# A change to a kernel

A Trainium2 kernel in raw Bass for eight cores. Each change is traced through the code before it is run; then its result is given, and at the end why.

## The inputs

From the reference program:

~~~python
kernel_name = 'mk_sandwich_d1_jaxref_1024_4a10fc'
def setup_inputs(seed: int = 0):
    np.random.seed(seed)
    _w = jnp.asarray
    def _L0_attn_setup():
        import jax, jax.numpy as jnp
        import numpy as np
        B, S, HID = (4, 1024, 1024)
        H, D = (16, 64)
        NEG_INF = -10000000000.0
        def rope_alternate(inputs, position, min_timescale=1.0, max_timescale=10000.0):
            d = inputs.shape[-1]
            half = d // 2
            fraction = 2.0 * jnp.arange(half, dtype=jnp.float32) / d
            timescale = min_timescale * (max_timescale / min_timescale) ** fraction
            sinusoid = position[:, :, None, None] / timescale
            sin, cos = (jnp.sin(sinusoid), jnp.cos(sinusoid))
            first, second = jnp.split(inputs, 2, axis=-1)
            return jnp.concatenate([(first * cos - second * sin).astype(inputs.dtype), (second * cos + first * sin).astype(inputs.dtype)], axis=-1)
        key = jax.random.key(seed)
        k1, k2, k3 = jax.random.split(key, 3)
        x = jax.random.normal(k1, (B, S, HID), dtype=jnp.float32)
        wqkv = jax.random.normal(k2, (HID, 3 * H * D), dtype=jnp.float32) * (1.0 / np.sqrt(HID))
        wo = jax.random.normal(k3, (H * D, HID), dtype=jnp.float32) * (1.0 / np.sqrt(H * D))
        return {'x': x, 'wqkv': wqkv, 'wo': wo}
    _L0_attn_in = _L0_attn_setup()
    def _L0_ffn_setup():
        import jax, jax.numpy as jnp
        import numpy as np
        HIDDEN = 1024
        INNER = 4096
        def _weight_quant(w):
            scale = 1.0 / jnp.clip(jnp.mean(jnp.abs(w)), 1e-05)
            wq = jnp.clip(jnp.round(w * scale), -1.0, 1.0) / scale
            return w + jax.lax.stop_gradient(wq - w)
        def _act_quant(x):
            scale = 127.0 / jnp.clip(jnp.max(jnp.abs(x), axis=-1, keepdims=True), 1e-05)
            xq = jnp.clip(jnp.round(x * scale), -128.0, 127.0) / scale
            return x + jax.lax.stop_gradient(xq - x)
        def _bitlinear(x, w):
            return jnp.einsum('bsi,oi->bso', _act_quant(x), _weight_quant(w))
        key = jax.random.key(seed)
        k0, k1, k2, k3 = jax.random.split(key, 4)
        x = jax.random.normal(k0, (4, 2048, HIDDEN), dtype=jnp.float32)
        w_gate = jax.random.normal(k1, (INNER, HIDDEN), dtype=jnp.float32) / np.sqrt(HIDDEN)
        w_up = jax.random.normal(k2, (INNER, HIDDEN), dtype=jnp.float32) / np.sqrt(HIDDEN)
        w_down = jax.random.normal(k3, (HIDDEN, INNER), dtype=jnp.float32) / np.sqrt(INNER)
        return {'x': x, 'w_gate': w_gate, 'w_up': w_up, 'w_down': w_down}
    _L0_ffn_in = _L0_ffn_setup()
    _d = {
        "L0_attn_x": _L0_attn_in["x"],
        "L0_attn_wqkv": _L0_attn_in["wqkv"],
        "L0_attn_wo": _L0_attn_in["wo"],
        "L0_ffn_w_gate": _L0_ffn_in["w_gate"],
        "L0_ffn_w_up": _L0_ffn_in["w_up"],
        "L0_ffn_w_down": _L0_ffn_in["w_down"],
    }
    _x0 = _d["L0_attn_x"]
    _d["L0_attn_x"] = jax.random.normal(jax.random.fold_in(jax.random.key(seed), 1), (4, 4096, 1024), dtype=_x0.dtype)
    del _x0
    return _d
~~~

## The kernel

This version passes the check below. Parts that the changes do not touch are left out, as marked.

~~~python
import numpy as np
import ml_dtypes
from contextlib import ExitStack
import concourse.bass as bass
import concourse.mybir as mybir
from concourse.bass_utils import run_bass_kernel_spmd
F32 = mybir.dt.float32
BF16 = mybir.dt.bfloat16
FP8 = mybir.dt.float8e4
AF = mybir.ActivationFunctionType
ALU = mybir.AluOpType
AX = mybir.AxisListType.X
B, S, DM, H, DH, INNER = 4, 4096, 1024, 16, 64, 4096
NT = 2048
NKB = S // 128
EPS = 1e-5
MAGIC = 12582912.0
PI = 3.14159274
C1 = 6.28125
C2 = 0.0019353071795864769
MASKED = -8e10
NCH = 8
NWT = 48
NWA = 24
NWB = 4 * (NWT - NWA)
FIRST = [(kind, j) for kind in "KVQ" for j in range(4)]
LATER = [(kind, j) for j in range(4) for kind in "KV"] + [("Q", j) for j in range(4)]
def units(c):
    return LATER if c else FIRST
def slot_of(c, kind, j):
    return units(c).index((kind, j)) % 3 * 1024
def before_unit(c, i):
    cc, ii = (c, i - 3) if i >= 3 else (c - 1, i + 9)
    if cc < 0:
        return None, 0
    kind, j = units(cc)[ii]
    return kind, 4 * cc + j + 1
M_ORDER = []
for h_ in range(H):
    for s_ in range(4):
        chunks = [(h_, 4 * s_ + j, c) for j in range(4)
                  for c in range((4 * s_ + j) // 2 + 1)]
        late = [(h_, s_ - 1, None)] if s_ else [(h_ - 1, 3, None)] if h_ else []
        M_ORDER += chunks[:4] + late + chunks[4:]
M_ORDER += [(H - 1, 3, None)]
NM = len(M_ORDER) // H
NG = 40
NB = 2 * NG
def rows_at(h, s_):
    return M_ORDER.index((h, s_, None)) + 1
def blocks_at(h):
    return M_ORDER.index((h, 0, 0)) if h < H else len(M_ORDER)
def key_block(u):
    h, r = divmod(u, NB)
    s_ = 0 if r < 8 else 1 if r < 24 else 2 if r < 48 else 3
    return h, s_, r - 4 * s_ * (s_ + 1)
COST = [0.0]
for u_ in range(NB):
    s_, kb_ = key_block(u_)[1:]
    COST.append(COST[-1] + (2.0 if kb_ < 8 * s_ else 2.25 - (kb_ // 2 - 4 * s_) / 2))
def maxima_at(u):
    h, s_, kb = key_block(u)
    if h == 0 and s_ < 3:
        a, b, r0, k = rows_at(0, s_), rows_at(0, s_ + 1), 4 * s_ * (s_ + 1), 8 * s_ + 8
    elif h == 0:
        a, b, r0, k = rows_at(0, 3), blocks_at(2), 48, 32
    else:
        a, b, r0, k = blocks_at(h + 1), blocks_at(h + 2), 0, NB
    done = (COST[u % NB] - COST[r0]) / (COST[r0 + k] - COST[r0])
    return a + int((b - a) * done)
def build_nc():
    nc = bass.Bass("TRN2", target_bir_lowering=False)
    es = ExitStack()
    x_h = nc.dram_tensor("xp", [S, DM], F32, kind="ExternalInput")
    wk_h = nc.dram_tensor("wk", [DM, DM], F32, kind="ExternalInput")
    wq_h = nc.dram_tensor("wq", [DM, DM], F32, kind="ExternalInput")
    wv_h = nc.dram_tensor("wv", [DM, DM], F32, kind="ExternalInput")
    wo_h = nc.dram_tensor("wo", [DM, DM], F32, kind="ExternalInput")
    wg_h = nc.dram_tensor("wgt", [DM, INNER], F32, kind="ExternalInput")
    wu_h = nc.dram_tensor("wut", [DM, INNER], F32, kind="ExternalInput")
    wd_h = nc.dram_tensor("wdt", [INNER, DM], F32, kind="ExternalInput")
    mask_h = nc.dram_tensor("masks", [128, 512], BF16, kind="ExternalInput")
    pos_h = nc.dram_tensor("pos", [128, 1024], F32, kind="ExternalInput")
    frac_h = nc.dram_tensor("frac", [128, 1], F32, kind="ExternalInput")
    idn_h = nc.dram_tensor("ident", [128, 128], BF16, kind="ExternalInput")
    zero_h = nc.dram_tensor("zeros", [2, NT], BF16, kind="ExternalInput")
    out_h = nc.dram_tensor("out", [NT, DM], F32, kind="ExternalOutput")
    kt_h = nc.dram_tensor("kt", [8 * 128, S], BF16, kind="Internal")
    qt_h = nc.dram_tensor("qt", [8 * 128, NT], BF16, kind="Internal")
    val_h = nc.dram_tensor("v", [128, NKB * 1040], BF16, kind="Internal")
    ls_h = nc.dram_tensor("ls", [H, NT], F32, kind="Internal")
    rl_h = nc.dram_tensor("rl", [H, NT], F32, kind="Internal")
    ws_h = nc.dram_tensor("ws", [128, 3], F32, kind="Internal")
    ctx_h = nc.dram_tensor("ctx", [128, 8 * NT], BF16, kind="Internal")
    w_in = [wg_h, wu_h, wd_h]
    esP = ExitStack()
    pj = esP.enter_context(nc.psum_tensor("pj", [128, 3072], F32))
    tp = [esP.enter_context(nc.psum_tensor("tp%d" % i, [128, 1024], BF16))
          for i in range(2)]
    esP.close()
    esP = ExitStack()
    sp = esP.enter_context(nc.psum_tensor("sp", [128, 1536], F32))
    acc = esP.enter_context(nc.psum_tensor("acc", [128, 1024], F32))
    mp = [esP.enter_context(nc.psum_tensor("mp%d" % i, [128, 512], F32))
          for i in range(3)]
    esP.close()
    esP = ExitStack()
    esP.enter_context(nc.psum_tensor("sp_acc", [128, 2560], F32))
    mt = [esP.enter_context(nc.psum_tensor("mt%d" % i, [128, 1024], BF16))
          for i in range(3)]
    esP.close()
    lp = es.enter_context(nc.psum_tensor("lp", [128, 2048], F32))
    cp = es.enter_context(nc.psum_tensor("cp", [128, 1024], F32))
    dp = es.enter_context(nc.psum_tensor("dp", [128, 1024], F32))
    def sbuf(stack, name, shape, dt):
        return stack.enter_context(nc.sbuf_tensor(name, shape, dt))
    idn = sbuf(es, "idn", [128, 128], BF16)
    msk = sbuf(es, "msk", [128, 512], BF16)
    wsum = sbuf(es, "wsum", [128, NWA + NWB], F32)
    wpt = sbuf(es, "wpt", [128, 4], F32)
    wal = sbuf(es, "wal", [128, 3 * 128], F32)
    wtot = sbuf(es, "wtot", [128, 4], F32)
    wsc = sbuf(es, "wsc", [128, 4], F32)
    wm = sbuf(es, "wm", [128, 4], F32)
    wm127 = sbuf(es, "wm127", [128, 4], F32)
    cc = sbuf(es, "cc", [128, 2], F32)
    esW = ExitStack()
    wt = sbuf(esW, "wt", [128, 2 * 2048], F32)
    esW.close()
    woS = sbuf(es, "woS", [128, 8 * 1024], BF16)
    esA = ExitStack()
    wvS = sbuf(esA, "wvS", [128, 8 * 1024], BF16)
    xin = sbuf(esA, "xin", [128, 4 * 1024], F32)
    xn = sbuf(esA, "xn", [128, 4 * 1024], BF16)
    xnT = sbuf(esA, "xnT", [128, 2 * 4096], BF16)
    cosT = sbuf(esA, "cosT", [128, S], F32)
    sinT = sbuf(esA, "sinT", [128, S], F32)
    t1 = sbuf(esA, "t1", [128, 1024], F32)
    t2 = sbuf(esA, "t2", [128, 1024], F32)
    pos = sbuf(esA, "pos_s", [128, 1024], F32)
    ang = sbuf(esA, "ang", [128, 2 * 1024], F32)
    trn = sbuf(esA, "trn", [128, 1024], F32)
    tq = sbuf(esA, "tq", [128, 1024], F32)
    tab = sbuf(esA, "tab", [128, 2 * 1024], F32)
    wkS = sbuf(esA, "wkS", [128, 8 * 1024], BF16)
    wqS = sbuf(esA, "wqS", [128, 8 * 1024], BF16)
    kst = sbuf(esA, "kst", [128, 4 * 1024], BF16)
    vst = sbuf(esA, "vst", [128, 2 * 1040], BF16)
    wab = sbuf(esA, "wab", [128, 2048], F32)
    frac = sbuf(esA, "frac_s", [128, 1], F32)
    inv = sbuf(esA, "inv", [128, 1], F32)
    bsa = sbuf(esA, "bsa", [128, 2 * 12], F32)
    mva = sbuf(esA, "mva", [128, 2 * 2], F32)
    rsa = sbuf(esA, "rsa", [128, 2 * 2], F32)
    esA.close()
    wgS = sbuf(es, "wgS", [128, 8 * 4096], FP8)
    wuS = sbuf(es, "wuS", [128, 8 * 4096], FP8)
    wdS = sbuf(es, "wdS", [128, 32 * 1024], FP8)
    w8S = [wgS, wuS, wdS]
    esB = ExitStack()
    kT = [sbuf(esB, "kT%d" % i, [128, S], BF16) for i in range(3)]
    qT = [sbuf(esB, "qT%d" % i, [128, NT], BF16) for i in range(3)]
    vP = [sbuf(esB, "vP%d" % i, [128, NKB * 130 + 64], BF16) for i in range(2)]
    pt = sbuf(esB, "pt", [128, 3 * 1024], BF16)
    st = [sbuf(esB, "st%d" % i, [128, NT], F32) for i in range(2)]
    lg = sbuf(esB, "lg", [128, 2 * 16], F32)
    rg = sbuf(esB, "rg", [128, 2 * 16], F32)
    wb = sbuf(esB, "wb", [128, 2 * 512], F32)
    rb = sbuf(esB, "rb", [64, NT], F32)
    cn = sbuf(esB, "cn", [64, NT], BF16)
    mc = sbuf(esB, "mc", [128, 32], F32)
    nm = sbuf(esB, "nm", [128, 4], F32)
# ... lines 173 to 200 left out
    def sem(name):
        return es.enter_context(nc.semaphore(name))
# ... lines 203 to 206 left out
    d_wk = [sem("d_wk%d" % i) for i in range(4)]
    d_wq = sem("d_wq")
    d_wv = sem("d_wv")
    d_x = [sem("d_x%d" % i) for i in range(4)]
    d_tab = [sem("d_tab%d" % i) for i in range(4)]
    d_ks = [sem("d_ks%d" % i) for i in range(4)]
    d_vs = [sem("d_vs0"), sem("d_vs1")]
    d_wt = [sem("d_wt0"), sem("d_wt1")]
    d_wu = [sem("d_wu0"), sem("d_wu1")]
    d_k = [sem("d_k%d" % i) for i in range(3)]
    d_v = [sem("d_v0"), sem("d_v1")]
    d_l = [sem("d_l0"), sem("d_l1")]
    d_lg = [sem("d_lg0"), sem("d_lg1")]
    d_wb = [sem("d_wb0"), sem("d_wb1")]
    d_wp = sem("d_wp")
    d_wa = sem("d_wa")
    d_rl = sem("d_rl")
    d_rb = sem("d_rb")
    d_ctx = sem("d_ctx")
    d_wo = sem("d_wo")
    d_ct = [sem("d_ct0"), sem("d_ct1")]
    d_xr = [sem("d_xr0"), sem("d_xr1")]
    d_xqT = sem("d_xqT")
    d_hqT = sem("d_hqT")
    d_out = [sem("d_out0"), sem("d_out1")]
    g_cst = sem("g_cst")
    g_ve = sem("g_ve")
    g_rs = sem("g_rs")
    g_kb = sem("g_kb")
    g_w8 = sem("g_w8")
    g_cn = sem("g_cn")
    g_r1 = sem("g_r1")
    g_r2 = sem("g_r2")
    g_r3 = sem("g_r3")
    s_inv = sem("s_inv")
    s_tab = sem("s_tab")
    s_ws = sem("s_ws")
    s_wb = sem("s_wb")
    s_xt = sem("s_xt")
    s_ve = sem("s_ve")
    s_exp = sem("s_exp")
    s_ev = sem("s_ev")
    s_silu = sem("s_silu")
    s_qt = sem("s_qt")
    v_red = sem("v_red")
    v_mv = sem("v_mv")
    v_xn = sem("v_xn")
    v_kr = sem("v_kr")
    v_qr = sem("v_qr")
    v_rot = sem("v_rot")
    v_wsum = sem("v_wsum")
    v_wsc = sem("v_wsc")
    v_m = sem("v_m")
    v_hl = sem("v_hl")
    v_rl = sem("v_rl")
    v_mv1 = sem("v_mv1")
    v_mv2 = sem("v_mv2")
# ... lines 264 to 284 left out
    def weight_src(n):
        wi, r = divmod(n, 16)
        if wi < 2:
            src = w_in[wi].ap()[(r // 2) * 128:(r // 2 + 1) * 128,
                                (r % 2) * 2048:(r % 2 + 1) * 2048]
        else:
            src = w_in[2].ap()[r * 256:(r + 1) * 256, :].rearrange(
                "(a p) f -> p a f", p=128)
        return src, wi, r * 2048
    def wt_half(n):
        if n < 32:
            return wt[:, (n % 2) * 2048:(n % 2 + 1) * 2048]
        return bass.AP(wt, (n % 2) * 2048, [[4096, 128], [1024, 2], [1, 1024]])
    def program_sync(e):
        e.dma_start(frac[:], frac_h.ap()).then_inc(d_frac, 16)
        e.dma_start(pos[:], pos_h.ap()).then_inc(d_pos, 16)
        e.dma_start(idn[:], idn_h.ap()).then_inc(d_idn, 16)
        def load_x(t):
            if t >= 4:
                e.wait_ge(v_xn, t - 3)
            e.dma_start(xin[:, (t % 4) * 1024:(t % 4 + 1) * 1024],
                        x_h.ap()[t * 128:(t + 1) * 128, :]
                        ).then_inc(d_x[t % 4], 16)
        def store_rot(n):
# ... lines 309 to 311 left out
            if r < 4:
                dst = bass.AP(kt_h, g * 256 * S + c * 512,
                              [[S, 128], [128 * S, 2], [1, 512]])
                src = bass.AP(kst, p * 1024, [[4096, 128], [512, 2], [1, 512]])
            else:
                dst = bass.AP(qt_h, g * 256 * NT + c * 256,
                              [[NT, 128], [128 * NT, 2], [1, 256]])
                src = bass.AP(kst, p * 1024, [[4096, 128], [512, 2], [1, 256]])
            e.dma_start(dst, src).then_inc(d_ks[p], 16)
        for t in range(8):
            load_x(t)
        e.dma_start(msk[:], mask_h.ap()).then_inc(d_msk, 16)
        for c in range(NCH):
            for r in range(8):
                store_rot(8 * c + r)
                if r < 4 and c + 2 < NCH:
                    load_x(4 * (c + 2) + r)
        for p in range(4):
            e.wait_ge(d_ks[p], 16 * 2 * NCH)
        def load_kq(h):
            g, j = divmod(h, 4)
            b = h % 3
            if h >= 3:
                e.wait_ge(t_pv, NB * (h - 2))
            for half in range(2):
                r0 = (2 * g + half) * 128 + j * 32
                e.dma_start(kT[b][half * 32:half * 32 + 32, :],
                            kt_h.ap()[r0:r0 + 32, :]).then_inc(d_k[b], 16)
                e.dma_start(qT[b][half * 32:half * 32 + 32, :],
                            qt_h.ap()[r0:r0 + 32, :]).then_inc(d_k[b], 16)
            if h >= 3:
                e.dma_start(qT[b][64:66, :], zero_h.ap()).then_inc(d_k[b], 16)
        def load_v(p):
            if p >= 2:
                e.wait_ge(t_pv, 2 * NB * (p - 1))
            e.dma_start(
                bass.AP(vP[p % 2], 0, [[NKB * 130 + 64, 128], [130, NKB], [1, 130]]),
                bass.AP(val_h, p * 130, [[NKB * 1040, 128], [1040, NKB], [1, 130]])
            ).then_inc(d_v[p % 2], 16)
        def sums(h, s_):
            e.wait_ge(s_ev, 4 * h + s_ + 1)
            e.dma_start(ls_h.ap()[h:h + 1, s_ * 512:(s_ + 1) * 512],
                        st[h % 2][64:65, s_ * 512:(s_ + 1) * 512]
                        ).then_inc(d_l[h % 2], 16)
        def load_sums(h):
            p = h % 2
            e.wait_ge(d_l[p], 64 * (h // 2 + 1))
            if h >= 2:
                e.wait_ge(v_rl, h - 1)
            e.dma_start(lg[:, p * 16:(p + 1) * 16],
                        bass.AP(ls_h, h * NT, [[16, 128], [1, 16]])
                        ).then_inc(d_lg[p], 16)
        def scale_sums(n):
            e.wait_ge(v_wsum, n + 1)
            e.dma_start(ws_h.ap(), wpt[:, 0:3]
                        ).then_inc(d_wp, 16)
            e.wait_ge(d_wp, 16 * (n + 1))
            e.dma_start(wal[:], bass.AP(ws_h, 0, [[0, 128], [1, 384]])
                        ).then_inc(d_wa, 16)
        def spread(h):
            e.wait_ge(v_rl, h + 1)
            e.dma_start(bass.AP(rl_h, h * NT, [[16, 128], [1, 16]]),
                        rg[:, (h % 2) * 16:(h % 2) * 16 + 16]
                        ).then_inc(d_rl, 16)
            e.wait_ge(d_rl, 16 * (h + 1))
            if h > 0:
                e.wait_ge(g_cn, h)
            e.dma_start(rb[:], bass.AP(rl_h, h * NT, [[0, 64], [1, NT]])
                        ).then_inc(d_rb, 16)
        def store_ctx(h):
            e.wait_ge(g_cn, h + 1)
            e.dma_start(ctx_h.ap()[(h % 2) * 64:(h % 2) * 64 + 64,
                                   (h // 2) * NT:(h // 2 + 1) * NT],
                        cn[:]).then_inc(d_ctx, 16)
        e.wait_ge(g_kb, 1)
        load_kq(0)
        e.wait_ge(t_q, 4 * NCH)
        load_kq(1)
        e.wait_ge(d_vs[0], 16 * 2 * NCH)
        e.wait_ge(d_vs[1], 16 * 2 * NCH)
        load_v(0)
        scale_sums(0)
        load_kq(2)
        load_v(1)
        for h in range(H):
            sums(h, 0)
            if h > 0:
                spread(h - 1)
            if h == 4:
                scale_sums(1)
            if h == 10:
                scale_sums(2)
            sums(h, 1)
            if h > 0:
                store_ctx(h - 1)
            sums(h, 2)
            sums(h, 3)
            load_sums(h)
            if h + 3 < H:
                load_kq(h + 3)
            if h % 2 == 1 and h // 2 + 2 < 8:
                load_v(h // 2 + 2)
        spread(H - 1)
        store_ctx(H - 1)
        e.wait_ge(d_ctx, 16 * H)
        def load_tile(ti):
            p = ti % 2
            e.dma_start(
                bass.AP(ctxS, p * 1024, [[2048, 128], [128, 8], [1, 128]]),
                bass.AP(ctx_h, ti * 128, [[8 * NT, 128], [NT, 8], [1, 128]])
            ).then_inc(d_ct[p], 16)
            e.dma_start(xr[:, p * 1024:(p + 1) * 1024],
                        x_h.ap()[ti * 256:ti * 256 + 128, :]
                        ).then_inc(d_xr[p], 16)
        load_tile(0)
        load_tile(1)
        for i in range(-1, 18):
# ... lines 429 to 441 left out
            if 0 <= k < 16:
                e.wait_ge(v_out, k + 1)
                e.dma_start(out_h.ap()[k * 128:(k + 1) * 128, :],
                            outb[:, (k % 2) * 1024:(k % 2 + 1) * 1024]
                            ).then_inc(d_out[k % 2], 16)
# ... lines 447 to 455 left out
        e.wait_ge(d_out[0], 16 * 8)
        e.wait_ge(d_out[1], 16 * 8)
    def program_gpsimd(e):
        e.memset(cc[:, 0:1], -0.5)
        e.memset(cc[:, 1:2], MAGIC)
        e.memset(bass.AP(vst, 64, [[2080, 128], [65, 32], [1, 1]]), 1.0)
        e.drain().then_inc(g_cst, 1)
        for g in range(4):
            e.dma_start(bass.AP(wkS, g * 256, [[8192, 128], [1024, 8], [1, 256]]),
                        wk_h.ap().rearrange("(a p) f -> p a f", p=128)
                        [:, :, g * 256:(g + 1) * 256]).then_inc(d_wk[g], 16)
        def load_wx(w, w_s, done):
            e.dma_start(bass.AP(w_s, 0, [[8192, 128], [1024, 8], [1, 1024]]),
                        w.ap().rearrange("(a p) f -> p a f", p=128)
                        ).then_inc(done, 16)
        load_wx(wv_h, wvS, d_wv)
        def rstd(n, mv, o, rs, done):
            e.tensor_scalar(rs[:, o + 1:o + 2], mv[:, o + 1:o + 2], EPS, None,
                            ALU.add).then_inc(g_ve, 1)
            e.wait_ge(g_ve, n + 1)
            e.tensor_tensor(rs[:, o:o + 1], rs[:, o + 1:o + 2], cc[:, 0:1],
                            ALU.pow).then_inc(done, 1)
        for t in range(4):
            e.wait_ge(v_mv, t + 1)
            rstd(t, mva, (t % 2) * 2, rsa, g_rs)
        load_wx(wq_h, wqS, d_wq)
        for g in range(4):
            e.wait_ge(d_tab[g], 16 * 8)
        e.drain()
        for b in range(3):
            e.memset(kT[b][64:128, :], 1.0)
        e.memset(qT[0][64:128, :], 0.0)
        e.drain().then_inc(g_kb, 1)
        for t in range(4, NKB):
            e.wait_ge(v_mv, t + 1)
            rstd(t, mva, (t % 2) * 2, rsa, g_rs)
        e.wait_ge(t_q, 4 * NCH)
        e.drain()
        for b in range(1, 3):
            e.memset(qT[b][64:128, :], 0.0)
        e.drain()
        for b in range(2):
            e.memset(vP[b][:, NKB * 130:NKB * 130 + 64], 0.0)
        e.memset(tri[:], 0.0)
        e.drain().then_inc(g_kb, 1)
        e.wait_ge(v_rot, 8 * NCH)
        e.wait_ge(s_ve, NKB)
        for p in range(4):
            e.wait_ge(d_ks[p], 16 * 2 * NCH)
        e.wait_ge(d_vs[0], 16 * 2 * NCH)
        e.wait_ge(d_vs[1], 16 * 2 * NCH)
        e.wait_ge(s_ws, NWA)
        def load_w(n):
            src = weight_src(n)[0]
            e.dma_start(wt_half(n), src).then_inc(d_wu[n % 2], 16)
        def ternary(n):
            src, wi, o = weight_src(n)
            e.wait_ge(d_wu[n % 2], 16 * (n // 2 + 1))
            w = [wt[:, i:i + 512] for i in range((n % 2) * 2048,
                                                 (n % 2) * 2048 + 2048, 512)]
            for i in range(4):
                e.tensor_scalar(w[i], w[i], wsc[:, wi:wi + 1], MAGIC,
                                ALU.mult, ALU.add)
            e.drain()
            for i in range(4):
                e.tensor_scalar(w[i], w[i], MAGIC + 1.0, MAGIC - 1.0, ALU.min,
                                ALU.max)
            e.drain()
# ... lines 524 to 526 left out
            for i in range(4):
                x = e.tensor_copy(w8S[wi][:, o + i * 512:o + (i + 1) * 512],
                                  w[i], saturate=False)
            x.then_inc(g_w8, 1)
            e.drain()
            if n + 2 < NWT:
                load_w(n + 2)
        def divide(h):
            e.wait_ge(d_rb, 16 * (h + 1))
            if h > 0:
                e.wait_ge(d_ctx, 16 * h)
            for i in range(0, NT, 512):
                x = e.tensor_tensor(cn[:, i:i + 512], st[h % 2][0:64, i:i + 512],
                                    rb[:, i:i + 512], ALU.mult)
            x.then_inc(g_cn, 1)
            e.drain()
# ... lines 543 to 555 left out
        e.dma_start(bass.AP(woS, 0, [[8192, 128], [1024, 8], [1, 1024]]),
                    wo_h.ap().rearrange("(p r) f -> r p f", r=128)
                    ).then_inc(d_wo, 16)
        divide(H - 1)
# ... lines 560 to 579 left out
    def program_scalar(e):
        def load_w(n):
            if n >= 2:
                e.wait_ge(s_ws, n - 1)
            e.dma_start(wt_half(n), weight_src(n)[0]).then_inc(d_wt[n % 2], 16)
        def weight_sum(n):
            e.wait_ge(d_wt[n % 2], 16 * (n // 2 + 1))
            e.drain()
            e.activation(wab[:], wt[:, (n % 2) * 2048:(n % 2 + 1) * 2048],
                         AF.Abs, accum_out=wsum[:, n:n + 1]).then_inc(s_ws, 1)
            if n + 2 < NWA:
                load_w(n + 2)
        def turned(t):
            c, j = divmod(t, 4)
            e.wait_ge(t_tp, t + 1)
            if c >= 2:
                e.wait_ge(t_q, 4 * (c - 1))
            e.activation(
                bass.AP(xnT, (c % 2) * 4096 + j * 128,
                        [[8192, 128], [512, 8], [1, 128]]),
                bass.AP(tp[t % 2], 0, [[1024, 128], [128, 8], [1, 128]]),
                AF.Copy).then_inc(s_xt, 1)
        def store_v(t):
            p = t % 2
            e.wait_ge(s_ve, t + 1)
            e.dma_start(val_h.ap()[:, t * 1040:(t + 1) * 1040],
                        vst[:, p * 1040:(p + 1) * 1040]).then_inc(d_vs[p], 16)
        def values(t):
            p, j = t % 2, t % 4
            e.wait_ge(t_v, t + 1)
            if t >= 2:
                e.wait_ge(d_vs[p], 16 * (t // 2))
            e.activation(
                bass.AP(vst, p * 1040, [[2080, 128], [65, 16], [1, 64]]),
                bass.AP(pj, slot_of(t // 4, "V", j),
                        [[3072, 128], [64, 16], [1, 64]]),
                AF.Copy).then_inc(s_ve, 1)
        e.wait_ge(d_frac, 16)
        e.activation(inv[:], frac[:], AF.Exp,
                     scale=-9.210340371976184).then_inc(s_inv, 1)
        for i in range(2):
# ... lines 621 to 635 left out
        for c in range(NCH):
            for i, (kind, j) in enumerate(units(c)):
                if kind == "V":
                    t = 4 * c + j
                    values(t)
                    if t > 0:
                        store_v(t - 1)
                if i in (3, 5, 7, 9) and c + 1 < NCH:
                    turned(4 * c + 4 + (i - 3) // 2)
                if i in (1, 5, 8, 10) and 1 <= c <= 6:
                    weight_sum(4 * (c - 1) + (1, 5, 8, 10).index(i))
            if c == 0:
# ... lines 648 to 650 left out
        def evacuate(h, s_):
            e.wait_ge(t_pv, NB * h + 4 * (s_ + 1) * (s_ + 2))
            if h >= 2:
                e.wait_ge(g_cn, h - 1)
            e.activation(st[h % 2][0:65, s_ * 512:(s_ + 1) * 512],
                         acc[0:65, s_ % 2 * 512:s_ % 2 * 512 + 512],
                         AF.Copy).then_inc(s_ev, 1)
        e.wait_ge(d_vs[0], 16 * 2 * NCH)
        e.wait_ge(d_vs[1], 16 * 2 * NCH)
        def load_wb(x):
            n, q = NWA + x // 4, x % 4
            src = weight_src(n)[0]
            src = src[:, q * 512:(q + 1) * 512] if n < 32 else \
                src[:, q // 2, q % 2 * 512:q % 2 * 512 + 512]
            e.dma_start(wb[:, x % 2 * 512:x % 2 * 512 + 512], src
                        ).then_inc(d_wb[x % 2], 16)
        def piece_sum(x):
            if x > 0:
                e.wait_ge(s_wb, x)
            if x + 1 < NWB:
                load_wb(x + 1)
            e.wait_ge(d_wb[x % 2], 16 * (x // 2 + 1))
            w = wb[:, x % 2 * 512:x % 2 * 512 + 512]
            e.activation(w, w, AF.Abs, accum_out=wsum[:, NWA + x:NWA + x + 1]
                         ).then_inc(s_wb, 1)
# ... lines 676 to 679 left out
        for u in range(NB * H):
            h, s_, kb = key_block(u)
            o = max(0, kb // 2 - 4 * s_) * 128
            e.wait_ge(t_qk, u + 1)
            if u >= 6:
                e.wait_ge(t_pv, u - 5)
            e.activation(pt[:, u % 6 * 512 + o:u % 6 * 512 + 512],
                         sp[:, u % 3 * 512 + o:u % 3 * 512 + 512],
                         AF.Exp, scale=0.125).then_inc(s_exp, 1)
            if kb == 3 and u > 3:
                evacuate(h if s_ else h - 1, (s_ - 1) % 4)
            if u % 8 == 1 and u // 8 < NWB:
                piece_sum(u // 8)
        evacuate(H - 1, 3)
# ... lines 694 to 709 left out
    def program_vector(e):
        def stats(t):
            p = t % 2
            x = (t % 4) * 1024
            e.wait_ge(d_x[t % 4], 16 * (t // 4 + 1))
            e.bn_stats(bsa[:, p * 12:p * 12 + 6], xin[:, x:x + 512])
            e.bn_stats(bsa[:, p * 12 + 6:p * 12 + 12],
                       xin[:, x + 512:x + 1024])
            if t >= 2:
                e.wait_ge(g_rs, t - 1)
            e.drain()
            e.bn_aggr(mva[:, p * 2:p * 2 + 2],
                      bsa[:, p * 12:p * 12 + 12]).then_inc(v_mv, 1)
        def normalise(t):
            p = t % 2
            x = (t % 4) * 1024
            e.wait_ge(g_rs, t + 1)
            if t >= 4:
                e.wait_ge(t_tp, t - 3)
            e.tensor_scalar(xn[:, x:x + 1024], xin[:, x:x + 1024],
                            mva[:, p * 2:p * 2 + 1], rsa[:, p * 2:p * 2 + 1],
                            ALU.subtract, ALU.mult).then_inc(v_xn, 1)
        def rotate(c, r):
            n, p = 8 * c + r, r % 4
            j = r % 4
            b = slot_of(c, "K" if r < 4 else "Q", j)
            if r < 4:
                e.wait_ge(t_k, 4 * c + j + 1)
# ... lines 738 to 743 left out
                b = bass.AP(t2, 0, [[1024, 128], [512, 2], [1, 512]])
            else:
                e.wait_ge(t_q, 4 * c + j + 1)
                w, read = 256, v_qr
# ... lines 748 to 792 left out
        for c in range(NCH):
            for r in range(8):
                if c + 1 < NCH and r < 4:
                    stats(4 * (c + 1) + r)
                if c % 2 == 0 and r == 0:
                    e.wait_ge(d_tab[c // 2], 16 * 8)
                rotate(c, r)
                if c + 1 < NCH and r < 4:
                    normalise(4 * (c + 1) + r)
        def weight_scales(n):
            e.wait_ge(d_wa, 16 * (n + 1))
            e.reduce_sum(wtot[:, n:n + 1],
                         bass.AP(wal, n, [[384, 128], [1, 1], [3, 128]]),
                         axis=AX)
            e.drain()
            e.tensor_scalar(wm[:, n:n + 1], wtot[:, n:n + 1], 1.0 / (INNER * DM),
                            1e-5, ALU.mult, ALU.max)
            e.drain()
            e.reciprocal(wsc[:, n:n + 1], wm[:, n:n + 1])
            e.tensor_scalar(wm127[:, n:n + 1], wm[:, n:n + 1], 1.0 / 127.0, None,
                            ALU.mult)
            e.drain().then_inc(v_wsc, 1)
        def partition_sums(n):
            a, b = ((0, 16), (16, 56), (56, 120))[n]
            e.reduce_sum(wpt[:, n:n + 1], wsum[:, a:b], axis=AX)
            e.drain().then_inc(v_wsum, 1)
        e.wait_ge(s_ws, NWA)
        partition_sums(0)
        e.wait_ge(g_kb, 2)
        def reciprocals(h):
            p = h % 2
            e.wait_ge(d_lg[p], 16 * (h // 2 + 1))
            if h >= 2:
                e.wait_ge(d_rl, 16 * (h - 1))
            e.reciprocal(rg[:, p * 16:(p + 1) * 16],
                         lg[:, p * 16:(p + 1) * 16]).then_inc(v_rl, 1)
        for n, (h, i, c) in enumerate(M_ORDER):
            e.wait_ge(t_m, n + 1)
            if c is None:
                e.tensor_copy(qT[h % 3][64:66, i * 512:(i + 1) * 512],
                              mt[n % 3][64:66, 0:512]).then_inc(v_m, 1)
            else:
                j, s_ = i % 4, i // 4
                w = 512 if i % 2 or c < i // 2 else 256
                if i % 4 == 0 and c == 0:
                    e.drain()
                e.reduce_max(mc[:, j * 8 + c:j * 8 + c + 1],
                             mp[n % 3][:, 0:w], axis=AX).then_inc(v_m, 1)
                if j == 3 and c == i // 2:
                    e.drain()
                    for a in range(2):
                        e.reduce_max(
                            nm[:, 2 * a:2 * a + 2],
                            bass.AP(mc, 16 * a, [[32, 128], [8, 2],
                                                 [1, 2 * s_ + 1 + a]]),
                            axis=AX, negate=True)
                    e.drain()
                    e.tensor_copy(bass.AP(tri, 64, [[264, 128], [66, 4]]),
# ... lines 851 to 866 left out
            if n == blocks_at(11) + 56:
                weight_scales(2)
            if h >= 2 and n == blocks_at(h) + 24:
                reciprocals(h - 2)
        reciprocals(H - 2)
        reciprocals(H - 1)
        e.wait_ge(d_ctx, 16 * H)
        def stats_of(src, o, bs, mv, done):
            e.bn_stats(bs[:, 0:6], src[:, o:o + 512])
            e.bn_stats(bs[:, 6:12], src[:, o + 512:o + 1024])
            e.drain()
            e.bn_aggr(mv[:], bs[:]).then_inc(done, 1)
        def front1(j):
            e.wait_ge(t_o, j + 1)
            stats_of(cp, 0, bs1, mv1, v_mv1)
        def front2(j):
            o = (j % 4) * 1024
            x1 = x1b[:, o:o + 1024]
            e.wait_ge(g_r1, j + 1)
            e.tensor_scalar(x1, cp[:], mv1[:, 0:1], rs1[:, 0:1],
                            ALU.subtract, ALU.mult).then_inc(v_or, 1)
            e.wait_ge(d_xr[j % 2], 16 * (j // 2 + 1))
            e.drain()
            e.tensor_add(x1, x1, xr[:, (j % 2) * 1024:(j % 2 + 1) * 1024]
                         ).then_inc(v_x1, 1)
            e.drain()
            stats_of(x1b, o, bs2, mv2, v_mv2)
        def front3(j):
# ... lines 895 to 899 left out
            e.drain()
            e.reduce_max(qs[:, 0:1], zb[:], axis=AX,
                         apply_absolute_value=True)
            e.drain()
            e.tensor_scalar(qs[:, 1:2], qs[:, 0:1], 1e-5, None, ALU.max)
# ... lines 905 to 918 left out
        def last1(k):
            e.wait_ge(t_dn, k + 1)
            stats_of(dp, 0, bs3, mv3, v_mv3)
        def last2(k):
            po = (k % 2) * 1024
            e.wait_ge(g_r3, k + 1)
            if k >= 2:
                e.wait_ge(d_out[k % 2], 16 * (k // 2))
            ob = outb[:, po:po + 1024]
            e.tensor_scalar(ob, dp[:], mv3[:, 0:1], rs3[:, 0:1],
                            ALU.subtract, ALU.mult).then_inc(v_dr, 1)
            e.drain()
            e.tensor_add(ob, ob, x1b[:, (k % 4) * 1024:(k % 4 + 1) * 1024]
                         ).then_inc(v_out, 1)
        def h_chunk(i, c):
            x, pa = 8 * i + c, c % 2
            s0 = (i % 2) * 2
            e.wait_ge(t_u, x + 1)
            e.wait_ge(s_silu, x + 1)
            e.scalar_tensor_tensor(
                hbuf[:, c * 512:(c + 1) * 512],
                lp[:, 1024 + pa * 512:1024 + (pa + 1) * 512],
                sgu[:, s0 + 1:s0 + 2], sgb[:, pa * 512:(pa + 1) * 512],
                ALU.mult, ALU.mult).then_inc(v_h, 1)
        def h_max(half):
            e.drain()
            e.reduce_max(hs[:, half:half + 1],
                         hbuf[:, half * 2048:(half + 1) * 2048], axis=AX,
                         apply_absolute_value=True)
        def h_quant(i):
            o = (i % 4) * 2
# ... lines 950 to 998 left out
    def program_tensor(e):
        def turn(t):
            e.wait_ge(v_xn, t + 1)
            if t >= 2:
                e.wait_ge(s_xt, t - 1)
            for k in range(8):
                o = (t % 4) * 1024 + k * 128
                i = e.transpose(tp[t % 2][:, k * 128:(k + 1) * 128],
                                xn[:, o:o + 128], idn[:])
            i.then_inc(t_tp, 1)
        def project(w, rhs, o, col, width):
            for k in range(8):
                i = e.matmul(pj[:, o:o + width],
                             w[:, k * 1024 + col:k * 1024 + col + 128],
                             rhs(k), start=(k == 0), stop=(k == 7))
            return i
# ... lines 1015 to 1017 left out
        for c in range(NCH):
            x0 = (c % 2) * 4096
            e.wait_ge(s_xt, 4 * (c + 1))
            def all_tokens(k):
                return xnT[:, x0 + k * 512:x0 + (k + 1) * 512]
            def own_tokens(k):
                return bass.AP(xnT, x0 + k * 512,
                               [[8192, 128], [256, 2], [1, 128]])
            def keys(g, o):
                if c == 0:
                    e.wait_ge(d_wk[g], 16)
                for half in range(2):
                    i = project(wkS, all_tokens, o + half * 512,
                                g * 256 + half * 128, 512)
                i.then_inc(t_k, 1)
            def queries(g, o):
                if c == 0 and g == 0:
                    e.wait_ge(d_wq, 16)
                for half in range(2):
                    i = project(wqS, own_tokens, o + half * 512,
                                g * 256 + half * 128, 256)
                i.then_inc(t_q, 1)
            def values(j, o):
                if c == 0 and j == 0:
                    e.wait_ge(d_wv, 16)
                for half in range(2):
                    for k in range(8):
                        i = e.matmul(
                            pj[:, o + half * 512:o + (half + 1) * 512],
                            xnT[:, x0 + k * 512 + j * 128:
                                x0 + k * 512 + (j + 1) * 128],
                            wvS[:, k * 1024 + half * 512:
                                k * 1024 + (half + 1) * 512],
                            start=(k == 0), stop=(k == 7))
                i.then_inc(t_v, 1)
            for i, (kind, j) in enumerate(units(c)):
                user, count = before_unit(c, i)
                if user == "K":
                    e.wait_ge(v_kr, count)
                elif user == "Q":
                    e.wait_ge(v_qr, count)
                elif user == "V":
                    e.wait_ge(s_ve, count)
                if kind == "K":
                    keys(j, i % 3 * 1024)
                elif kind == "Q":
                    queries(j, i % 3 * 1024)
                else:
                    values(j, i % 3 * 1024)
                if i in (3, 5, 7, 9) and c + 1 < NCH:
                    turn(4 * c + 4 + (i - 3) // 2)
        e.wait_ge(s_ve, NKB)
        e.wait_ge(v_kr, 4 * NCH)
        e.wait_ge(v_qr, 4 * NCH)
        e.wait_ge(d_msk, 16)
        e.wait_ge(g_kb, 2)
        def maxima(n):
            h, i, c = M_ORDER[n]
            k, q = kT[h % 3], qT[h % 3]
            if n >= 3:
                e.wait_ge(v_m, n - 2)
            if c is None:
                e.wait_ge(v_hl, 4 * h + i + 1)
                for j in range(4):
                    x = e.transpose(mt[n % 3][0:66, j * 128:(j + 1) * 128],
                                    tri[:, j * 66:(j + 1) * 66], idn[:])
                x.then_inc(t_m, 1)
                return
            if i == 0:
                e.wait_ge(d_k[h % 3], 80 * (h // 3) + 64)
            last = c == i // 2
            w = 512 if i % 2 or not last else 256
            x = e.matmul(mp[n % 3][:, 0:w], q[:, i * 128:(i + 1) * 128],
                         k[:, c * 512:c * 512 + w], start=True,
                         stop=not last)
            if last:
                x = e.matmul(mp[n % 3][:, w - 256:w], idn[:], msk[:, 256:512],
                             start=False, stop=True)
            x.then_inc(t_m, 1)
        def scores(u):
            h, s_, kb = key_block(u)
            k, q = kT[h % 3], qT[h % 3]
            j = max(0, kb // 2 - 4 * s_)
            if kb == 0:
                e.wait_ge(v_m, rows_at(h, s_))
            if u >= 3:
                e.wait_ge(s_exp, u - 2)
            o = u % 3 * 512
            x = e.matmul(sp[:, o + j * 128:o + 512],
                         k[:, kb * 128:(kb + 1) * 128],
                         q[:, s_ * 512 + j * 128:(s_ + 1) * 512],
                         start=True, stop=kb < 8 * s_)
            if kb >= 8 * s_:
                a = kb % 2
                x = e.matmul(sp[:, o + j * 128:o + (j + 1) * 128], idn[:],
                             msk[:, a * 128:(a + 1) * 128], start=False,
                             stop=True)
            x.then_inc(t_qk, 1)
        def context(u):
            h, s_, kb = key_block(u)
            o = max(0, kb // 2 - 4 * s_) * 128
            if kb == 0 and h % 2 == 0 and s_ == 0:
                e.wait_ge(d_v[h // 2 % 2], 16 * (h // 4 + 1))
            if kb == 0 and 4 * h + s_ >= 2:
                e.wait_ge(s_ev, 4 * h + s_ - 1)
            e.wait_ge(s_exp, u + 1)
            vo = kb * 130 + (h % 2) * 65
            ao, po = s_ % 2 * 512, u % 6 * 512
            x = e.matmul(acc[:, ao + o:ao + 512], vP[h // 2 % 2][:, vo:vo + 128],
                         pt[:, po + o:po + 512], start=(kb == 0),
                         stop=(kb == 8 * s_ + 7))
            x.then_inc(t_pv, 1)
        for n in range(maxima_at(0)):
            maxima(n)
        scores(0)
        for u in range(1, NB * H + 2):
            if u < NB * H:
                if key_block(u)[2] == 0:
                    for n in range(maxima_at(u - 1), maxima_at(u)):
                        maxima(n)
                    scores(u)
                else:
                    scores(u)
                    for n in range(maxima_at(u - 1), maxima_at(u)):
                        maxima(n)
# ... lines 1143 to 1146 left out
        def out_proj(ti):
            e.wait_ge(d_ct[ti % 2], 16 * (ti // 2 + 1))
            if ti > 0:
                e.wait_ge(v_or, ti)
            for ni in range(2):
                for p in range(8):
                    o = (ti % 2) * 1024 + p * 128
                    i = e.matmul(
                        cp[:, ni * 512:(ni + 1) * 512], ctxS[:, o:o + 128],
                        woS[:, p * 1024 + ni * 512:p * 1024 + (ni + 1) * 512],
                        start=(p == 0), stop=(p == 7))
            i.then_inc(t_o, 1)
# ... lines 1159 to 1192 left out
            if ti > 0:
                down(ti - 1)
        down(15)
    with nc.Block() as block:
        @block.sync
        def _(sync):
            program_sync(sync)
        @block.gpsimd
        def _(gpsimd):
            program_gpsimd(gpsimd)
        @block.vector
        def _(vector):
            program_vector(vector)
        @block.scalar
        def _(scalar):
            program_scalar(scalar)
        @block.tensor
        def _(tensor):
            program_tensor(tensor)
    return nc
def _host_inputs(core, x, wk, wq, wv, wo, wg, wu, wd):
    b, par = core // 2, core % 2
    tiles = np.array([[2 * i + par, 2 * i + 1 - par] for i in range(16)])
    own = (tiles[:, 0:1] * 128 + np.arange(128)[None, :]).reshape(-1)
    both = (tiles.reshape(-1)[:, None] * 128
            + np.arange(128)[None, :]).reshape(-1)
    kq = np.arange(128)
    m_own = np.where(kq[:, None] <= kq[None, :], 0.0, MASKED)
    m_other = np.full((128, 128), 0.0 if par else MASKED)
    masks = np.concatenate([m_own, m_other, m_own.T, m_other.T], axis=1)
    masks = np.ascontiguousarray(masks.astype(np.float32)).astype(
        ml_dtypes.bfloat16)
    pos = both.astype(np.float32).reshape(4, 1, 1024)
    pos = np.ascontiguousarray(
        np.broadcast_to(pos, (4, 32, 1024)).reshape(128, 1024))
    frac = np.ascontiguousarray(
        np.tile(2.0 * np.arange(32) / 64.0, 4).astype(np.float32)[:, None])
    ident = np.eye(128, dtype=np.float32).astype(ml_dtypes.bfloat16)
    zeros = np.zeros((2, NT), dtype=np.float32).astype(ml_dtypes.bfloat16)
    return dict(xp=np.ascontiguousarray(x[b][both]), wk=wk, wq=wq, wv=wv,
                wo=wo, wgt=wg, wut=wu, wdt=wd, masks=masks, pos=pos,
                frac=frac, ident=ident, zeros=zeros), own
def kernel(L0_attn_x, L0_attn_wqkv, L0_attn_wo, L0_ffn_w_gate, L0_ffn_w_up,
           L0_ffn_w_down):
    x = np.ascontiguousarray(np.asarray(L0_attn_x, dtype=np.float32))
    wqkv = np.asarray(L0_attn_wqkv, dtype=np.float32)
    wo = np.ascontiguousarray(np.asarray(L0_attn_wo, dtype=np.float32))
    wg = np.ascontiguousarray(np.asarray(L0_ffn_w_gate, dtype=np.float32).T)
    wu = np.ascontiguousarray(np.asarray(L0_ffn_w_up, dtype=np.float32).T)
    wd = np.ascontiguousarray(np.asarray(L0_ffn_w_down, dtype=np.float32).T)
    def by_quads(w):
        w = w.reshape(DM, 4, 4, 2, 32).transpose(0, 1, 3, 2, 4)
        return np.ascontiguousarray(w.reshape(DM, DM))
    wq = by_quads(wqkv[:, 0:1024])
    wk = by_quads(wqkv[:, 1024:2048])
    wv = np.ascontiguousarray(wqkv[:, 2048:3072])
    nc = build_nc()
    in_maps, rowmaps = [], []
    for core in range(8):
        im, rows = _host_inputs(core, x, wk, wq, wv, wo, wg, wu, wd)
        in_maps.append(im)
        rowmaps.append(rows)
    res = run_bass_kernel_spmd(nc, in_maps, core_ids=list(range(8)))
    out = np.empty((B, S, DM), dtype=np.float32)
    for core in range(8):
        b = core // 2
        out[b][rowmaps[core]] = np.asarray(res.results[core]["out"],
                                           dtype=np.float32)
    return out
~~~

## The check

Each version is built for the chip and then run in the instruction-level simulator with its race detector on. The run must end, and the outputs must be finite and agree with the reference within bounds. A version can fail by a data race, a semaphore race, a deadlock, NaN or inf, wrong values, a read of memory that it has not written, or a refusal by the build. The simulator fills memory that was never written with NaN and refuses most reads of bytes that still belong to an earlier tile.

## Change 1, to the kernel above

~~~diff
--- before.py
+++ after.py
@@ -79,11 +79,12 @@
     wg_h = nc.dram_tensor("wgt", [DM, INNER], F32, kind="ExternalInput")
     wu_h = nc.dram_tensor("wut", [DM, INNER], F32, kind="ExternalInput")
     wd_h = nc.dram_tensor("wdt", [INNER, DM], F32, kind="ExternalInput")
-    mask_h = nc.dram_tensor("masks", [128, 512], BF16, kind="ExternalInput")
+    mask_h = nc.dram_tensor("masks", [128, 256], BF16, kind="ExternalInput")
     pos_h = nc.dram_tensor("pos", [128, 1024], F32, kind="ExternalInput")
     frac_h = nc.dram_tensor("frac", [128, 1], F32, kind="ExternalInput")
     idn_h = nc.dram_tensor("ident", [128, 128], BF16, kind="ExternalInput")
-    zero_h = nc.dram_tensor("zeros", [2, NT], BF16, kind="ExternalInput")
+    krow_h = nc.dram_tensor("krow", [64, S], BF16, kind="ExternalInput")
+    qrow_h = nc.dram_tensor("qrow", [64, NT], BF16, kind="ExternalInput")
     out_h = nc.dram_tensor("out", [NT, DM], F32, kind="ExternalOutput")
     kt_h = nc.dram_tensor("kt", [8 * 128, S], BF16, kind="Internal")
     qt_h = nc.dram_tensor("qt", [8 * 128, NT], BF16, kind="Internal")
@@ -115,7 +116,7 @@
     def sbuf(stack, name, shape, dt):
         return stack.enter_context(nc.sbuf_tensor(name, shape, dt))
     idn = sbuf(es, "idn", [128, 128], BF16)
-    msk = sbuf(es, "msk", [128, 512], BF16)
+    msk = sbuf(es, "msk", [128, 256], BF16)
     wsum = sbuf(es, "wsum", [128, NWA + NWB], F32)
     wpt = sbuf(es, "wpt", [128, 4], F32)
     wal = sbuf(es, "wal", [128, 3 * 128], F32)
@@ -232,6 +233,7 @@
     g_cst = sem("g_cst")
     g_ve = sem("g_ve")
     g_rs = sem("g_rs")
+    d_row = sem("d_row")
     g_kb = sem("g_kb")
     g_w8 = sem("g_w8")
     g_cn = sem("g_cn")
@@ -340,7 +342,7 @@
                 e.dma_start(qT[b][half * 32:half * 32 + 32, :],
                             qt_h.ap()[r0:r0 + 32, :]).then_inc(d_k[b], 16)
             if h >= 3:
-                e.dma_start(qT[b][64:66, :], zero_h.ap()).then_inc(d_k[b], 16)
+                e.dma_start(qT[b][64:66, :], qrow_h.ap()[0:2, :]).then_inc(d_k[b], 16)
         def load_v(p):
             if p >= 2:
                 e.wait_ge(t_pv, 2 * NB * (p - 1))
@@ -383,7 +385,7 @@
             e.dma_start(ctx_h.ap()[(h % 2) * 64:(h % 2) * 64 + 64,
                                    (h // 2) * NT:(h // 2 + 1) * NT],
                         cn[:]).then_inc(d_ctx, 16)
-        e.wait_ge(g_kb, 1)
+        e.wait_ge(d_row, 16 * 4)
         load_kq(0)
         e.wait_ge(t_q, 4 * NCH)
         load_kq(1)
@@ -481,18 +483,15 @@
         load_wx(wq_h, wqS, d_wq)
         for g in range(4):
             e.wait_ge(d_tab[g], 16 * 8)
-        e.drain()
         for b in range(3):
-            e.memset(kT[b][64:128, :], 1.0)
-        e.memset(qT[0][64:128, :], 0.0)
-        e.drain().then_inc(g_kb, 1)
+            e.dma_start(kT[b][64:128, :], krow_h.ap()).then_inc(d_row, 16)
+        e.dma_start(qT[0][64:128, :], qrow_h.ap()).then_inc(d_row, 16)
         for t in range(4, NKB):
             e.wait_ge(v_mv, t + 1)
             rstd(t, mva, (t % 2) * 2, rsa, g_rs)
         e.wait_ge(t_q, 4 * NCH)
-        e.drain()
         for b in range(1, 3):
-            e.memset(qT[b][64:128, :], 0.0)
+            e.dma_start(qT[b][64:128, :], qrow_h.ap()).then_inc(d_row, 16)
         e.drain()
         for b in range(2):
             e.memset(vP[b][:, NKB * 130:NKB * 130 + 64], 0.0)
@@ -818,7 +817,8 @@
             e.drain().then_inc(v_wsum, 1)
         e.wait_ge(s_ws, NWA)
         partition_sums(0)
-        e.wait_ge(g_kb, 2)
+        e.wait_ge(g_kb, 1)
+        e.wait_ge(d_row, 16 * 6)
         def reciprocals(h):
             p = h % 2
             e.wait_ge(d_lg[p], 16 * (h // 2 + 1))
@@ -1070,7 +1070,8 @@
         e.wait_ge(v_kr, 4 * NCH)
         e.wait_ge(v_qr, 4 * NCH)
         e.wait_ge(d_msk, 16)
-        e.wait_ge(g_kb, 2)
+        e.wait_ge(g_kb, 1)
+        e.wait_ge(d_row, 16 * 6)
         def maxima(n):
             h, i, c = M_ORDER[n]
             k, q = kT[h % 3], qT[h % 3]
@@ -1091,7 +1092,7 @@
                          k[:, c * 512:c * 512 + w], start=True,
                          stop=not last)
             if last:
-                x = e.matmul(mp[n % 3][:, w - 256:w], idn[:], msk[:, 256:512],
+                x = e.matmul(mp[n % 3][:, w - 256:w - 128], idn[:], msk[:, 128:256],
                              start=False, stop=True)
             x.then_inc(t_m, 1)
         def scores(u):
@@ -1106,12 +1107,10 @@
             x = e.matmul(sp[:, o + j * 128:o + 512],
                          k[:, kb * 128:(kb + 1) * 128],
                          q[:, s_ * 512 + j * 128:(s_ + 1) * 512],
-                         start=True, stop=kb < 8 * s_)
-            if kb >= 8 * s_:
-                a = kb % 2
+                         start=True, stop=kb < 8 * s_ or kb % 2 == 1)
+            if kb >= 8 * s_ and kb % 2 == 0:
                 x = e.matmul(sp[:, o + j * 128:o + (j + 1) * 128], idn[:],
-                             msk[:, a * 128:(a + 1) * 128], start=False,
-                             stop=True)
+                             msk[:, 0:128], start=False, stop=True)
             x.then_inc(t_qk, 1)
         def context(u):
             h, s_, kb = key_block(u)
@@ -1218,8 +1217,15 @@
             + np.arange(128)[None, :]).reshape(-1)
     kq = np.arange(128)
     m_own = np.where(kq[:, None] <= kq[None, :], 0.0, MASKED)
-    m_other = np.full((128, 128), 0.0 if par else MASKED)
-    masks = np.concatenate([m_own, m_other, m_own.T, m_other.T], axis=1)
+    krow = np.zeros((64, 16, 2, 128), dtype=np.float32)
+    qrow = np.zeros((64, 16, 128), dtype=np.float32)
+    krow[0:2] = 1.0
+    for t in range(16):
+        krow[2 + t, t, 1] = 1.0
+        qrow[2 + t, t] = 0.0 if par else MASKED
+    krow = krow.reshape(64, S).astype(ml_dtypes.bfloat16)
+    qrow = qrow.reshape(64, NT).astype(ml_dtypes.bfloat16)
+    masks = np.concatenate([m_own, m_own.T], axis=1)
     masks = np.ascontiguousarray(masks.astype(np.float32)).astype(
         ml_dtypes.bfloat16)
     pos = both.astype(np.float32).reshape(4, 1, 1024)
@@ -1228,10 +1234,9 @@
     frac = np.ascontiguousarray(
         np.tile(2.0 * np.arange(32) / 64.0, 4).astype(np.float32)[:, None])
     ident = np.eye(128, dtype=np.float32).astype(ml_dtypes.bfloat16)
-    zeros = np.zeros((2, NT), dtype=np.float32).astype(ml_dtypes.bfloat16)
     return dict(xp=np.ascontiguousarray(x[b][both]), wk=wk, wq=wq, wv=wv,
                 wo=wo, wgt=wg, wut=wu, wdt=wd, masks=masks, pos=pos,
-                frac=frac, ident=ident, zeros=zeros), own
+                frac=frac, ident=ident, krow=krow, qrow=qrow), own
 def kernel(L0_attn_x, L0_attn_wqkv, L0_attn_wo, L0_ffn_w_gate, L0_ffn_w_up,
            L0_ffn_w_down):
     x = np.ascontiguousarray(np.asarray(L0_attn_x, dtype=np.float32))
~~~

### Trace

1. The diff, hunk by hunk.
 - Inputs: `masks` goes from 512 to 256 columns; `zeros` goes; `krow` [64, S] and `qrow` [64, NT] arrive.
 - SBUF `msk` becomes [128, 256]; new semaphore `d_row`.
 - `load_kq` for h >= 3 reloads `qT[b][64:66]` from `qrow[0:2]`; sync waits `d_row` 64 in place of `g_kb` 1 before `load_kq(0)`.
 - GpSimd: the memsets of rows 64:128 of `kT[0..2]`, `qT[0]`, `qT[1..2]` become six DMAs, each adding 16 to `d_row`; two drains and one `g_kb` increment go.
 - Vector and tensor: `g_kb` 2 becomes `g_kb` 1 plus `d_row` 96.
 - `maxima` masks 128 columns with `msk[:, 128:256]`; `scores` adds the mask only for even kb.
 - Host: builds `krow`, `qrow` and the shorter mask.

2. Host arithmetic. `krow` rows 0 and 1 are ones; row 2+t is one on the second half of key pair t. `qrow` row 2+t is MASKED (par 0) or 0 (par 1) on own query tile t. The dot product over rows 66..81 for query tile t and key tile (t', a) is therefore qrow[2+t, t] when t = t' and a = 1, else 0. That equals the old `m_other`. Rows 82..127 are zero times zero, finite.

3. `scores`, first trip: s_=0, kb=0, j=0. The own mask goes to the first 128 columns with `msk[:, 0:128]` = m_own, and stop falls on the mask matmul. At kb=1, stop is True on the first matmul and the queries from tile 0 on get the offset on tile 0 only. Middle trip: s_=2, kb=17 gives j=0, and key tile 8 meets query tile 8. Last trip: s_=3, kb=31 gives j=3, tile 15 only. For kb < 8*s_ the query tiles lie above the key tile, so the product is 0. The values agree with the old form.

4. `maxima`: for i=0, w=256 and the own mask goes to columns 0:128 with m_own.T; columns 128:256 get the offset inside the first matmul. For i=1, c=0, w=512: the mask covers 256:384, and key tile 1's second half is 384:512. Correct. The bank is one 512-column fp32 `mp[n % 3]`, as before.

5. Do the qT rows survive? For h >= 3 only rows 64:66 are rewritten, with `qrow[0:2]`, which is zero on the host; rows 66:128 stay. Vector writes only rows 64:66 (`qT[h % 3][64:66, ...]`). The count of five DMAs per reload still matches `80 * (h // 3) + 64`. Closed.

6. Do the new DMAs hit live bytes? Offsets from the base of esA, in KiB: wvS 0, xin 16, xn 32, xnT 40, cosT 56, sinT 72, t1 88, t2 92, pos 96, ang 100, trn 108, tq 112, tab 116, wkS 124, wqS 140. The fp8 weights take 0..96, so kT0..2 lie at 96..120, qT0 at 120..124, qT1 and qT2 at 124..132. The first four DMAs overlay pos, ang, trn, tq and tab, and follow `e.wait_ge(d_tab[g], 16 * 8)` for every g, so the table stores out of tab have landed. The table code is partly left out; the printed waits are unchanged.

7. The qT1 and qT2 DMAs overlay wkS. They follow `e.wait_ge(t_q, 4 * NCH)`; the last units of chunk 7 are Q, and matmuls complete in program order, so every K read of wkS is over. The removed drains ordered GpSimd's own engine work (`rstd` on rsa), which touches none of these bytes. The remaining drain before the vP memset and the one carrying `g_kb` stay. Closed for data.

8. `g_kb` now gets one increment, and the printed vector and tensor waits ask for 1. Some lines of `program_scalar` are left out and are not judged.

9. First reads of the new rows: tensor `maxima` and the vector copies wait `d_row` 96, which is the total of six DMAs times 16. A wait for the full total can be met in only one way. Closed.

10. The other `d_row` wait is in sync: `e.wait_ge(d_row, 16 * 4)` before `load_kq(0)`. Must its 64 come from the first four DMAs? GpSimd issues four, runs `rstd` for t = 4..31, waits `t_q` 32, then issues two more onto the same semaphore. No GpSimd line waits on `d_row` between the groups, and nothing makes the fifth DMA follow the sync wait.

11. Does sync reach the wait before the fifth DMA can be issued? Before it, sync runs `store_rot` for all 64 n and waits `d_ks[p]` 16*2*NCH. Those stores include the queries of chunk 7, whose rotation follows `e.wait_ge(t_q, 4 * c + j + 1)` = 32. So t_q is 32 before sync gets there, and the fifth and sixth DMAs may already be in flight or done.

12. Can the increments mix? The Trainium skill's DMA page states that a DMA's engines finish independently, that two DMAs are not ordered by sharing an engine or queue, and that with two in flight on one semaphore a later one's early completions can fill an earlier one's count. So 64 may be DMAs 1, 2, 5 and 6, or any mix of their single increments, while 3 or 4 is still open. `t_q` orders the fifth DMA after projections, not after the first four landing; long elapsed time is not an order.

13. Is the data hurt? `load_kq(0)` writes partitions 0:64 of kT[0] and qT[0], disjoint from 64:128, and any DMA 1..6 is issued after the `d_tab` waits. So no bytes race; the fault lies in the wait itself. The passing code gives four back-to-back `wk` loads four semaphores, `d_wk[0..3]`, which avoids this shape.

14. Deadlock? `d_row` reaches 96 with no dependence on sync's `load_kq`; GpSimd's `t_q` wait depends only on projections. No cycle.

15. Weighing: values, layouts and data order hold. The intermediate threshold 64 on a semaphore that two unordered later DMAs also raise is certain in structure on every schedule, and a race detector that tracks increments should report it at sync's wait. The forecast is a semaphore race.

Verdict before the run: it fails with a semaphore race (chance of passing: 12 in 100).

### Result

The version failed with a semaphore race.

~~~text
SemaphoreRace: SP (I-242) waits for semaphore $156 d_row >= 64, which can be met by Pool (I-962) (incremented it to 16), Pool (I-963) (incremented it to 32), Pool (I-964) (incremented it to 48), Pool (I-965) (incremented it to 64) and also by Pool (I-964) (incremented it to 48), Pool (I-965) (incremented it to 64), Pool (I-1079) (incremented it to 80), Pool (I-1080) (incremented it to 96): on hardware the wait may pass after either.
~~~

## Trying a fix

Steps 10 to 12 found this fault: SP I-242 is sync's `d_row` wait for 64, which Pool I-962 to I-965 or I-964, I-965, I-1079, I-1080 can meet. Asking for the total, 96, leaves no uncounted increment; tensor and vector already wait for it.

~~~diff
--- before.py
+++ after.py
@@ -386,5 +386,5 @@
                                    (h // 2) * NT:(h // 2 + 1) * NT],
                         cn[:]).then_inc(d_ctx, 16)
-        e.wait_ge(d_row, 16 * 4)
+        e.wait_ge(d_row, 16 * 6)
         load_kq(0)
         e.wait_ge(t_q, 4 * NCH)
~~~

All three printed `d_row` waits now need all six increments of 16, so no subset can meet one. Sync has already waited for the stores of chunk 7, which need `t_q` 32, the count that Pool awaits before its last two DMAs; neither waits for `load_kq(0)`, so no cycle forms. The bytes stay disjoint. The remaining risk is a left-out scalar wait on `g_kb`, whose total fell to 1, or a value fault the race hid. Chance of passing: 86 in 100.

The patched version passed the check.

The run confirms that a wait for the full 96 in sync passes the check, with no deadlock and no second fault behind it; it was not run on a chip. The patch cures the fault with more order than needed: `load_kq(0)`, which uses only `kT[0]` and `qT[0]`, now also waits for the row DMAs into `qT[1]` and `qT[2]`, so that possible overlap is given up. The printed lines show no other `d_row` wait to mend.

## Why change 1 failed

The deciding rule is from the Trainium skill's DMA page: DMAs on one queue complete in no promised order, so a partial total of a semaphore that later DMAs may already be raising names no particular DMA. An uncounted increment would be safe if ordered after the wait, or after the increments that the wait counts. Before the change, `g_kb` was raised by 1 from drains in Pool order.

On a chip. By the code the failing version would keep its data (not run): every row DMA is issued after the `d_tab` waits, `load_kq(0)` writes partitions 0:64 only, and tensor and vector wait for the full total before the new rows are used.

The trace in hindsight. The forecast of the trace was right. Step 12 decided it, on the ground laid in steps 10 and 11; these three hold. Step 1 counts two drains gone beside the `g_kb` increment; the diff removes three, the third being the one that carried that increment. Step 9 lists the vector copies among the first reads of the new rows; by the printed code they read `mt` and write `qT[h % 3][64:66, ...]`, and they too must be ordered after the row DMAs. Recounted: 64 stores over four `d_ks` semaphores give 256 each, equal to `16 * 2 * NCH`; reloads give 5 times 16 = 80. Steps 6 and 11 lean partly on left-out table, `rotate` and `store_rot` lines, and step 8 leaves unseen lines unjudged. The patched version keeps the change's mask arithmetic, overlays and removed drains and passes, so the check found no fault in what steps 2 to 8 examine.

To carry over. When engine memsets signalled by in-order drains become DMAs on one semaphore, check each wait below the final total: if later DMAs raise that semaphore and are ordered neither after that wait nor after the landing of the DMAs it counts, wait for the full total where its extra order is acceptable, or give the later group its own semaphore.
